# A change to a kernel

A Trainium2 kernel in Tile for eight cores. Each change is traced through the code before it is run; then its result is given, and at the end why.

## The inputs

From the reference program:

~~~python
kernel_name = 'mk_conv_attn_hybrid_d2_conv_nhwc96_61e016'
~~~

The reference program's inputs, by name, type and shape, before any split over the cores:

~~~text
x: bfloat16 [32, 56, 56, 96]
L0_conv_ln_w: bfloat16 [96]
L0_conv_ln_b: bfloat16 [96]
L0_conv_w_in: bfloat16 [96, 384]
L0_conv_b_in: bfloat16 [384]
L0_conv_conv_w: bfloat16 [3, 3, 192, 96]
L0_conv_conv_b: bfloat16 [96]
L1_attn_w1: bfloat16 [192, 96]
L1_attn_bn1_gamma: bfloat16 [192]
L1_attn_bn1_beta: bfloat16 [192]
L1_attn_bn1_mean: bfloat16 [192]
L1_attn_bn1_var: bfloat16 [192]
L1_attn_r: bfloat16 [192, 192]
L1_attn_i: bfloat16 [192, 192]
L1_attn_rb: bfloat16 [192]
L1_attn_ib: bfloat16 [192]
L1_attn_w2: bfloat16 [96, 192]
L1_attn_bn2_gamma: bfloat16 [96]
L1_attn_bn2_beta: bfloat16 [96]
L1_attn_bn2_mean: bfloat16 [96]
L1_attn_bn2_var: bfloat16 [96]
L1_ffn_W1: bfloat16 [384, 96]
L1_ffn_b1: bfloat16 [384]
L1_ffn_W2: bfloat16 [96, 384]
L1_ffn_b2: bfloat16 [96]
~~~

## The kernel

This version passes the check below. Parts that the changes do not touch are left out, as marked.

~~~python
import heapq
from types import SimpleNamespace
import numpy as np
import ml_dtypes
from concourse import mybir
from concourse.libnrt import ArmIdentity
from concourse.kernels.custom_comms.operand import get_peer_info
F32 = mybir.dt.float32
F16 = mybir.dt.float16
BF = mybir.dt.bfloat16
U16 = mybir.dt.uint16
I32 = mybir.dt.int32
ACT = mybir.ActivationFunctionType
ALU = mybir.AluOpType
ET = mybir.EngineType
MAGIC = float(1.5 * 2**31)
P = 112
J = 28
C = 96
H = 192
NS = 28
EPS = 1e-5
def input_shard_spec():
    return {"x": (("core_a", "core_b", "hbm"), None, None, None)}
def _dft_tables():
    N = 3136
# ... lines 27 to 79 left out
NI = 4
class _Buf:
    def __init__(self, tag, make):
        self.tag, self.make, self.users, self.tile, self.slot = tag, make, 0, None, None
    @property
    def t(self):
        if self.tile is None:
            self.tile = self.make()
        return self.tile
SAME, CROSS = 130.0, 200.0
class _Op:
    def __init__(self, engs, fn, deps, alloc, bufs, bias, dma, lag):
        self.engs, self.fn, self.deps, self.alloc, self.bufs = engs, fn, deps, alloc, bufs
        self.bias, self.dma, self.lag = bias, dma, lag
        self.start = self.eng = None
class _Sched:
    def __init__(self, caps):
        self.caps, self.ops, self.last, self.readers, self.bias = caps, [], {}, {}, 0
    def buf(self, tag, make):
        return _Buf(tag, make)
    def add(self, engs, fn, r=(), w=(), alloc=(), dma=None, lag=0):
        deps, bufs = set(), []
        me = len(self.ops)
        for k in r:
            if k in self.last:
                deps.add(self.last[k])
        for k in w:
            if k in self.last:
                deps.add(self.last[k])
            deps.update(self.readers.get(k, ()))
        for k in r:
            self.readers.setdefault(k, []).append(me)
        for k in w:
            self.last[k] = me
            self.readers[k] = []
        for k in {id(b): b for b in [(k[0] if isinstance(k, tuple) else k) for k in (*r, *w)] if isinstance(b, _Buf)}.values():
            bufs.append(k)
            k.users += 1
        deps.discard(me)
        self.ops.append(_Op(engs, fn, deps, alloc, bufs, self.bias, dma, lag))
    def run(self, weight):
        self.weight = weight
        ops, n = self.ops, len(self.ops)
# ... lines 123 to 128 left out
        for i in range(n - 1, -1, -1):
            o = ops[i]
            c = min(c for _, c in o.engs) + o.lag + (2000 + sum(o.dma) if o.dma else 0)
            tail[i] = c + max((tail[s] for s in succ[i]), default=0.0)
        prio = [tail[i] + ops[i].bias for i in range(n)]
        slots = {k: list(range(v)) for k, v in self.caps.items()}
        free, avail, events, done_at = {}, [], [], [0.0] * n
        lanes, dfree = [0.0] * 8, 0.0
        avail = sorted((i for i in range(n) if not left[i]), key=lambda i: -prio[i])
        t, started = 0.0, 0
        def ready(o, e):
            return max((done_at[d] + ops[d].lag + (SAME if ops[d].eng == e else CROSS) for d in o.deps), default=0.0)
        while started < n:
            virt, rest = {}, []
            for i in avail:
                o = ops[i]
                if any(len(slots[b.tag]) < sum(c.tag == b.tag for c in o.alloc) for b in o.alloc):
                    rest.append(i)
                    continue
                best = None
                for e, c in o.engs:
                    rt = ready(o, e)
                    at = max(virt.get(e, 0), free.get(e, 0), t, rt)
                    score = at + c + self.weight.get(e, 0.0) * c
                    if best is None or score < best[0]:
                        best = (score, e, c, at, rt)
                _, e, c, at, rt = best
                if o.dma and lanes[len(o.dma) - 1] > t:
                    at = rt = max(at, lanes[len(o.dma) - 1])
                if at > t:
                    if at == rt:
                        heapq.heappush(events, (at, -1, ""))
                    if max(free.get(e, 0), rt) <= t or rt <= max(virt.get(e, 0), free.get(e, 0), t):
                        virt[e] = at + c
                    rest.append(i)
                    continue
                o.start, o.eng = t, e
                started += 1
                free[e] = end = t + c
                if o.dma:
                    iss = t
                    for d in o.dma:
                        iss += c / len(o.dma)
                        dfree = max(dfree, iss + 650) + d
                        lanes.pop(0)
                        lanes.append(dfree + 900)
                    end = dfree + 900
                for b in o.alloc:
                    b.slot = slots[b.tag].pop(0)
                heapq.heappush(events, (free[e], -1, ""))
                heapq.heappush(events, (end + o.lag + SAME, i, ""))
                done_at[i] = end
            avail = rest
            if started == n:
                break
            assert events, "stuck"
            t = max(t, events[0][0])
            fresh = False
            while events and events[0][0] <= t:
                _, i, kind = heapq.heappop(events)
                if i < 0:
                    continue
                if kind:
                    slots[kind].append(i)
                    continue
                for s in succ[i]:
                    left[s] -= 1
                    if not left[s]:
                        avail.append(s)
                        fresh = True
                for b in ops[i].bufs:
                    b.users -= 1
                    if b.users == 0:
                        heapq.heappush(events, (t + CROSS - SAME, b.slot, b.tag))
            if fresh:
                avail.sort(key=lambda i: -prio[i])
        self.makespan = max(done_at)
        return sorted(range(n), key=lambda i: ops[i].start)
GROUPS = ((0, 16), (16, 12))
BANKS = tuple(range(0, J, 4))
SC = 7
PIECES = [[(0, 28)]] * 3 + [[(0, 16), (16, 8), (24, 4)]]
CAPS = {
    "ps": 8, "xn4": 7, "tT": 3, "hb": 3, "zs": 2, "zl": 2, "za": 2, "zb": 2, "gt": 6, "us": 2, "ul": 2,
    "yT": 4, "qT": 3, "hh": 3, "f1": 3,
}
VARIANTS = [(1000.0 * b, wd, wa) for b in (3, 5, 7, 9, 12, 15) for wd, wa in ((0, 0), (0.5, 0.25), (1, 0.5))]
def _act(n, ap=0):
    return 60 + n / 1.2 + 93 * ap
def _d1(n):
    return 75 + n / 0.96
def _d2(n):
    return 75 + n * 0.53
def _d4(n):
    return 75 + n * 0.265
def _pool(n):
    return 110 + n * 1.94
def _pe(cols):
    return 15 + cols * 0.515
SCALE = [("D", _d1(384)), ("P", _pool(384)), ("A", 920.0)]
NORM = [("D", 2 * _d1(384) + 130), ("P", 2 * _pool(384) + 100), ("A", 1280.0)]
def _plan(S, K, BIAS):
    def ps32():
        return S.buf("ps", lambda: K.psum(F32))
    def ps16():
        return S.buf("ps", lambda: K.psum(F16))
    def wk(tag, shape, dt, nm=None):
        return S.buf(tag, lambda: K.wk.tile(shape, dt, name=nm or tag, tag=nm or tag, bufs=CAPS[tag]))
    def ring(tag):
        b = S.buf(tag, None)
        b.make = lambda: K.rings[tag][b.slot]
        return b
    def evac(out, in_, n, r, w, relu=False, func=None):
        S.add(
            [("A", _act(n)), ("D", _d1(n) + 10)],
            lambda e: K.copy(e, out(), in_(), relu),
            r=r,
            w=w,
        )
    def stats_ops(i, src, key, tag):
        st, rs = K.small(f"st{tag}{i}", [P, J, 3]), K.small(f"rs{tag}{i}", [P, J])
        for b in BANKS:
            def bn(e, b=b):
                stv = st()[:].rearrange("p (a b) s -> p a (b s)", b=2)
                for a in range(b // 2, b // 2 + 2):
                    K.nc.vector.bn_stats(
                        out=stv[:, a, :], in_=src()[:, 2 * a : 2 * a + 2, 0:C].rearrange("p j c -> p c j")
                    )
            S.add([("D", 540)], bn, r=[(key, b)], w=[("st" + tag, i, b)])
        for g, (j0, n) in enumerate(GROUPS):
            S.add(
                [("D", 1560 + 210 * (tag == "c")), ("P", 2800 + 500 * (tag == "c"))],
                lambda e, j0=j0, n=n: K.rsq(e, st(), rs(), j0, n, tag == "c"),
                r=[("st" + tag, i, b) for b in range(j0, j0 + n, 4)],
                w=[("rs" + tag, i, g)],
            )
        return st, rs
    def bc(ap, n):
        return ap.unsqueeze(2).to_broadcast([P, n, C])
    def front(i):
        S.bias = (NI - 1 - i) * BIAS
        xt, hpk = (lambda: K.xt[i]), ("hp", i % 2)
        _, rs1 = stats_ops(i, xt, ("x", i), "a")
        for j0 in BANKS:
            g = 0 if j0 < 16 else 1
            pt, xn = ps16(), wk("xn4", [P, 4, C], F16)
            S.add(
                SCALE,
                lambda e, xn=xn, j0=j0: K.scale(e, xn.t[:], xt(), rs1(), j0, 4),
                r=[("rsa", i, g), (("x", i), j0)],
                w=[xn],
                alloc=[xn],
            )
            S.add(
                [("E", _pe(4 * P))],
                lambda e, pt=pt, xn=xn: K.transposes(pt.t, xn.t, 0, C),
                r=[xn],
# ... lines 286 to 308 left out
        for j0 in BANKS:
            pc = ps32()
            def conv(e, pc=pc, j0=j0):
                first = True
                h = K.hp[i % 2]
                for u in range(j0 - 1, j0 + 5):
                    lo, hi = max(u - 1, j0), min(u + 1, j0 + 3)
                    for ky in range(3):
                        K.nc.tensor.matmul(
                            pc.t[0:P, (lo - j0) * C : (hi + 1 - j0) * C],
                            lhsT=h[:, u + 1, 2 * ky : 2 * ky + P],
                            rhs=K.wc[:, ky, lo - u + 1 : hi - u + 2, :].rearrange("p r c -> p (r c)"),
                            start=first,
                            stop=(u == j0 + 4 and ky == 2),
# ... lines 323 to 327 left out
            S.add(
                [("A", _act(384))],
                lambda e, pc=pc, j0=j0: K.nc.scalar.activation(
                    t1()[:, j0 : j0 + 4, :], pc.t[0:P, 0:384].rearrange("p (j c) -> p j c", c=C), ACT.Silu
                ),
                r=[pc],
# ... lines 334 to 344 left out
        for g, (g0, n) in enumerate(GROUPS):
            zs = wk("zs", [P, 16, H], BF)
            for j0 in range(g0, g0 + n, 4):
                tn = wk("xn4", [P, 4, C], F16)
                S.add(
                    SCALE,
# ... lines 351 to 354 left out
                )
                pt, tT, hb = ps16(), ring("tT"), wk("hb", [P, 4, H], BF)
                S.add(
                    [("E", _pe(4 * P))],
# ... lines 359 to 364 left out
                for k in range(0, 4, 2):
                    ph, pz = ps32(), ps32()
                    def proj(e, ph=ph, tT=tT, k=k):
                        for q in range(2):
                            K.nc.tensor.matmul(
                                ph.t[0:P, q * H : (q + 1) * H],
                                lhsT=tT.t[:, (k + q) * P : (k + q + 1) * P],
                                rhs=K.w1T[:],
                                start=True,
                                stop=True,
                            )
                    S.add([("E", _pe(2 * H))], proj, r=[tT, "w1T", ("ones", "tT")], w=[ph], alloc=[ph])
                    evac(
                        lambda hb=hb, k=k: hb.t[:, k : k + 2, :],
# ... lines 379 to 411 left out
    def spectral(i):
        S.bias = (NI - 1 - i) * BIAS
        for s0 in range(0, NS, SC):
            zl, za, zb, us = (wk("zl", [P, SC, H], BF), ring("za"), wk("zb", [P, SC, H], BF), wk("us", [P, SC, H], BF))
            S.add(
                [("S", 380)],
                lambda e, zl=zl, s0=s0: K.nc.sync.dma_start(out=zl.t[:], in_=K.zrows[i][:, s0 : s0 + SC, :]),
                r=[("zd", i, 0), ("zd", i, 1)],
                w=[zl],
# ... lines 421 to 441 left out
            for si in range(0, SC, 2):
                n = min(2, SC - si)
                gts = []
                for k in range(si, si + n):
                    pg, gt = ps32(), wk("gt", [P, 2, H], BF)
                    gts.append(gt)
                    def step2(e, pg=pg, za=za, zb=zb, k=k, s=s0 + k):
                        for g in range(2):
                            o = pg.t[0:P, g * H : (g + 1) * H]
                            K.nc.tensor.matmul(o, lhsT=K.s2t[:, s, 0, g, :], rhs=za.t[:, k, :], start=True, stop=False)
                            K.nc.tensor.matmul(o, lhsT=K.s2t[0:P, s, 1, g, :], rhs=zb.t[:, k, :], start=False, stop=True)
# ... lines 453 to 468 left out
                def step3(e, pu=pu, gts=gts, s=s0 + si):
                    for k, gt in enumerate(gts):
                        for g in range(2):
                            K.nc.tensor.matmul(
                                pu.t[0:P, k * H : (k + 1) * H],
                                lhsT=K.s3t[:, s + k, g, :],
                                rhs=gt.t[:, g, :],
                                start=(g == 0),
                                stop=(g == 1),
                            )
# ... lines 479 to 486 left out
            S.add(
                [("S", 380)],
                lambda e, us=us, s0=s0: K.nc.sync.dma_start(out=K.urows[i][:, s0 : s0 + SC, :], in_=us.t[:]),
                r=[(us, k) for k in range(0, SC, 2)],
                w=[("ud", i, s0)],
                dma=[870.0],
            )
    def back(i):
        S.bias = (NI - 1 - i) * BIAS
        t1 = lambda: K.t1s[i]
        for g0, n in GROUPS:
            ul = wk("ul", [P, 16, H], BF)
            S.add(
                [("S", 1520)],
# ... lines 501 to 506 left out
            for j0 in range(g0, g0 + n, 4):
# ... lines 508 to 510 left out
                    def step4(e, py=py, ul=ul, o=j0 - g0, hf=hf):
                        for q in range(4):
                            K.nc.tensor.matmul(
                                py.t[0:C, q * P : (q + 1) * P],
                                lhsT=ul.t[:, o + q, hf * C : (hf + 1) * C],
                                rhs=K.d4[:],
                                start=True,
                                stop=True,
                            )
# ... lines 520 to 530 left out
                def outp(e, po=po, yT=yT):
                    for q in range(4):
                        for hf in range(2):
                            K.nc.tensor.matmul(
                                po.t[0:P, q * C : (q + 1) * C],
                                lhsT=yT.t[:, hf, q * P : (q + 1) * P],
                                rhs=K.w2T[:, hf, :],
                                start=(hf == 0),
                                stop=(hf == 1),
                            )
                S.add([("E", _pe(8 * P))], outp, r=[(yT, 0), (yT, 1), "w2T", ("ones", "yT")], w=[po], alloc=[po])
                S.add(
                    [("D", _d1(384))],
                    lambda e, po=po, j0=j0: K.nc.vector.tensor_tensor(
                        out=t1()[:, j0 : j0 + 4, :],
                        in0=t1()[:, j0 : j0 + 4, :],
# ... lines 547 to 553 left out
        for g, (g0, n) in enumerate(GROUPS):
            for j0 in range(g0, g0 + n, 4):
                un = wk("xn4", [P, 4, C], F16)
                S.add(
                    NORM,
                    lambda e, un=un, j0=j0: K.norm(e, un.t[:], t1(), st(), rs(), j0, 4),
                    r=[("rsc", i, g), (("t1", i), j0), ("stc", i, j0)],
                    w=[un],
                    alloc=[un],
                )
                S.add([("D", _d4(384))], lambda e, un=un: K.qmul(un.t[:], un.t[:]), w=[un])
                pt, qT, hh = ps16(), ring("qT"), wk("hh", [128, 3, 4 * P], F16)
                S.add(
                    [("E", _pe(4 * P))],
                    lambda e, pt=pt, un=un: K.transposes(pt.t, un.t, 0, C),
                    r=[un],
                    w=[pt],
                    alloc=[pt, qT, hh],
                )
                evac(lambda qT=qT: qT.t[0:C, :], lambda pt=pt: pt.t[0:C, 0 : 4 * P], 4 * P, [pt], [qT])
                for m in range(3):
                    ph = ps32()
                    S.add(
                        [("E", _pe(4 * P))],
                        lambda e, ph=ph, qT=qT, m=m: K.nc.tensor.matmul(
                            ph.t[:, 0 : 4 * P], lhsT=K.fw1T[:, m, :], rhs=qT.t[:], start=True, stop=True
                        ),
                        r=[qT, "fw1T", ("ones", "qT")],
                        w=[ph],
                        alloc=[ph],
                    )
                    evac(lambda hh=hh, m=m: hh.t[:, m, :], lambda ph=ph: ph.t[:, 0 : 4 * P], 4 * P, [ph], [(hh, m)])
                    S.add(
                        [("D", 260)],
                        lambda e, hh=hh, m=m: K.nc.vector.tensor_scalar(
                            out=hh.t[:, m, :],
                            in0=hh.t[:, m, :],
                            scalar1=K.b1[:, m : m + 1],
                            scalar2=0.0,
                            op0=ALU.add,
                            op1=ALU.max,
                        ),
                        r=["fb"],
                        w=[(hh, m)],
                    )
                S.add([("D", _d4(3 * 4 * P))], lambda e, hh=hh: K.qmul(hh.t[:], hh.t[:]), w=[(hh, m) for m in range(3)])
                pf, f1 = ps32(), wk("f1", [P, 4, C], F16)
                def ffn2(e, pf=pf, hh=hh):
                    for q in range(4):
                        for m in range(3):
                            K.nc.tensor.matmul(
                                pf.t[0:P, q * C : (q + 1) * C],
                                lhsT=hh.t[:, m, q * P : (q + 1) * P],
                                rhs=K.fw2T[:, m, :],
                                start=(m == 0),
                                stop=(m == 2),
                            )
                S.add([("E", _pe(12 * P))], ffn2, r=[(hh, m) for m in range(3)] + ["fw2T"], w=[pf], alloc=[pf, f1])
                evac(
                    lambda f1=f1: f1.t[:], lambda pf=pf: pf.t[0:P, 0:384].rearrange("p (j c) -> p j c", c=C), 384, [pf], [f1]
                )
                S.add(
                    [("D", _d2(384)), ("P", _pool(384))],
                    lambda e, f1=f1: K.eng(e).tensor_tensor(
                        out=f1.t[:], in0=f1.t[:], in1=K.b2[:].unsqueeze(1).to_broadcast([P, 4, C]), op=ALU.add
                    ),
                    r=["fb"],
                    w=[f1],
                )
                S.add(
                    [("D", _d2(384)), ("P", _pool(384))],
                    lambda e, f1=f1, j0=j0: K.eng(e).tensor_tensor(
                        out=K.xt[i][:, j0 : j0 + 4, :], in0=f1.t[:], in1=t1()[:, j0 : j0 + 4, :], op=ALU.add
                    ),
                    r=[f1, (("t1", i), j0)],
                    w=[(("x", i), j0)],
                )
        for k, (j0, n) in enumerate(PIECES[i]):
            part = [(("x", i), b) for b in range(j0, j0 + n, 4)]
            S.add([("P", 700)], lambda e, k=k: K.send(i, k), r=part, w=[("sent", i, k)], lag=2500 + n * 270.0)
            S.add([("S", 380)], lambda e, k=k: K.store(i, k), r=part, w=[("out", i, k)], dma=[150 + 88.0 * n])
            S.bias = -1e6
            for lo, hi in ((1, 3), (3, 5), (5, 7), (7, 8)) if n == J else ((1, 8),):
                S.add(
                    [("S", 850.0)],
                    lambda e, k=k, lo=lo, hi=hi: K.collect(i, k, lo, hi),
                    r=[("sent", i, k)],
                    dma=[(100 + 65.0 * n) * (hi - lo)],
                )
            S.bias = (NI - 1 - i) * BIAS
    def arrive(key, t):
        S.add([("L" + str(key), 1.0)], lambda e: None, w=[key], lag=t)
    def prep():
        nc, A = K.nc, K.pre
        S.bias = NI * BIAS
        V = None if nc is None else nc.vector
        for i in range(NI):
            for b in BANKS:
                arrive((("x", i), b), (3900, 7700, 14300, 18700)[i])
        for k, t in (
            ("ldc", 8600), ("lde", 9700), ("ldb", 14900), ("lda", 16700), ("ldf", 16700), ("ld1", 12000), ("ld2", 27400), ("ld3", 31600)
        ):
            arrive(k, t)
        S.add([("D", 1150)], lambda e: nc.vector.tensor_copy(A.cw16, A.cwb), r=["ldc"], w=["cw16"])
        pwt, pb = S.buf("ps", lambda: K.psum(BF)), ps32()
        def tr(e):
            for h in range(2):
                nc.tensor.transpose(pwt.t[0:C, h * C : (h + 1) * C], A.win[:, h * C : (h + 1) * C], A.idb[0:C, 0:C])
        S.add([("E", 250)], tr, r=["ldc"], w=[pwt], alloc=[pwt])
        def lnbm(e):
            for h in range(2):
                nc.tensor.matmul(
                    pb.t[0:C, h : h + 1], lhsT=A.win[:, h * C : (h + 1) * C], rhs=A.lnb, start=True, stop=True
                )
        S.add([("E", 250)], lnbm, r=["ldc"], w=[pb], alloc=[pb])
        def centre(e):
            V = nc.vector
            for h in range(2):
                V.tensor_tensor(out=A.wf[:, h, :], in0=pwt.t[0:C, h * C : (h + 1) * C], in1=A.lnw, op=ALU.mult)
            V.tensor_reduce(out=A.red, in_=A.wf, axis=mybir.AxisListType.X, op=ALU.add)
            V.tensor_scalar(out=A.red, in0=A.red, scalar1=1.0 / C, scalar2=None, op0=ALU.mult)
            for h in range(2):
                V.tensor_scalar(
                    out=A.w16[:, h, 0:C], in0=A.wf[:, h, :], scalar1=A.red[:, h, :], scalar2=None, op0=ALU.subtract
                )
                V.tensor_tensor(out=A.w16[:, h, C : C + 1], in0=pb.t[0:C, h : h + 1], in1=A.bin[:, h : h + 1], op=ALU.add)
        S.add([("D", 2000)], centre, r=["ldc", pwt, pb], w=["w16"])
        for ky in range(3):
            pw = ps32()
            def comp(e, pw=pw, ky=ky):
                for r in range(3):
                    for h in range(2):
                        nc.tensor.matmul(
                            pw.t[0 : C + 1, r * C : (r + 1) * C],
                            lhsT=A.w16[:, h, :],
                            rhs=A.cw16[:, h, ky * 3 + 2 - r, :],
                            start=(h == 0),
                            stop=(h == 1),
                        )
            S.add([("E", 500)], comp, r=["w16", "cw16"], w=[pw], alloc=[pw])
            S.add(
                [("D", 390), ("A", 320)],
                lambda e, pw=pw, ky=ky: K.copy(
                    e, K.wc[0 : C + 1, ky], pw.t[0 : C + 1, 0 : 3 * C].rearrange("p (r c) -> p r c", r=3), False
                ),
                r=[pw],
                w=[("wc", ky)],
            )
        S.add(
            [("D", 170)],
            lambda e: nc.vector.tensor_tensor(
                out=K.wc[C : C + 1, 1, 1, :], in0=K.wc[C : C + 1, 1, 1, :], in1=A.cb, op=ALU.add
            ),
            r=["lde"],
            w=[("wc", 1)],
        )
        def fold(e, pref, np_, nh):
            eng = K.eng(e)
            g, b, m, v, sc, sh, ve, t = (getattr(A, pref + k) for k in ("gamma", "beta", "mean", "var", "sc", "sh", "ve", "t"))
            eng.tensor_scalar(out=ve, in0=v, scalar1=EPS, scalar2=None, op0=ALU.add)
            K.rsqrt(eng, t, sc, ve, 2)
            eng.tensor_tensor(out=sc, in0=sc, in1=g, op=ALU.mult)
            eng.tensor_tensor(out=sh, in0=m, in1=sc, op=ALU.mult)
            eng.tensor_tensor(out=sh, in0=b, in1=sh, op=ALU.subtract)
        S.add([("D", 2500), ("P", 3600)], lambda e: fold(e, "bn1", C, 2), r=["ldb"], w=["bn1"])
        S.add([("D", 2500), ("P", 3600)], lambda e: fold(e, "bn2", C, 1), r=["ldb"], w=["bn2"])
        def w1op(e):
            V = nc.vector
            V.tensor_reduce(out=A.red1, in_=A.w1, axis=mybir.AxisListType.X, op=ALU.add)
            V.tensor_scalar(out=A.red1, in0=A.red1, scalar1=1.0 / C, scalar2=None, op0=ALU.mult)
            for h in range(2):
                V.tensor_scalar(
                    out=A.w1s[:, h, 0:C],
                    in0=A.w1[:, h, :],
                    scalar1=A.red1[:, h, :],
                    scalar2=A.bn1sc[:, h : h + 1],
                    op0=ALU.subtract,
                    op1=ALU.mult,
                )
                V.tensor_copy(A.w1s[:, h, C : C + 1], A.bn1sh[:, h : h + 1])
        S.add([("D", 1200)], w1op, r=["lda", "bn1"], w=["w1s"])
        def w2op(e):
            V = nc.vector
            V.tensor_scalar(out=A.w2s[:, :, 0:C], in0=A.w2, scalar1=A.bn2sc, scalar2=None, op0=ALU.mult)
            V.tensor_copy(A.w2s[:, 0, C : C + 1], A.bn2sh)
            V.memset(A.w2s[:, 1, C : C + 1], 0.0)
        S.add([("D", 500)], w2op, r=["lda", "bn2"], w=["w2s"])
        for src, dst, nm in (("w1s", "w1T", "w1T"), ("w2s", "w2T", "w2T")):
            pt = ps16()
            def trw(e, pt=pt, src=src):
                for h in range(2):
                    nc.tensor.transpose(pt.t[0 : C + 1, h * C : (h + 1) * C], getattr(A, src)[:, h, :], K.id16[0:C, 0:C])
# ... lines 746 to 754 left out
        S.add(
            [("E", 350)],
            lambda e: nc.tensor.matmul(pab.t[0:P, 0 : 2 * H], lhsT=A.ones, rhs=A.rows, start=True, stop=True),
            r=["lda"],
            w=[pab],
            alloc=[pab],
        )
        evac(lambda: K.ab[:].rearrange("p a h -> p (a h)"), lambda: pab.t[0:P, 0 : 2 * H], 2 * H, [pab], ["ab"])
        S.bias = -50000.0
        for tag in ("tT", "qT", "yT"):
            for k in range(CAPS[tag]):
                S.add(
                    [("P", 850 if tag == "yT" else 450)],
                    lambda e, tag=tag, k=k: K.eng(e).memset(K.rings[tag][k][C:128], 1.0),
                    w=[("ones", tag)],
                )
        S.bias = NI * BIAS
        def quant(e, src, dst):
            nc.vector.tensor_copy(dst, src)
            K.qmul(dst, dst)
        def quantb(e):
            quant(e, A.fb1, A.fb1q)
            nc.vector.tensor_copy(K.b1[:], A.fb1q)
            quant(e, A.fb2, K.b2[:])
        S.add([("D", 500)], lambda e: quant(e, A.fw1, A.fw1q), r=["ldf"], w=["fw1q"])
# ... lines 780 to 782 left out
        def trf(e):
            for g in range(3):
                nc.tensor.transpose(p1.t[0:C, g * 128 : (g + 1) * 128], A.fw1q[:, g * C : (g + 1) * C], K.id16[:, :])
        def trg(e):
            for g in range(3):
                nc.tensor.transpose(
                    p2.t[:, g * C : (g + 1) * C], A.fw2q[:, g * 128 : (g + 1) * 128], K.id16[0:C, 0:C]
                )
# ... lines 791 to 794 left out
    prep()
    for i in range(NI):
        front(i)
        spectral(i)
        back(i)
def _best(K):
    best = None
    for bias, wd, wa in VARIANTS:
        S = _Sched(CAPS)
        _plan(S, K, bias)
        order = S.run({"D": wd, "A": wa})
        if best is None or S.makespan < best[0].makespan:
            best = S, order
    return best
def kernel(tc, ins, outs):
    nc = tc.nc
    out = outs[0]
    ins = {k: v[tuple(slice(None) for _ in v.shape)] for k, v in ins.items()}
    x = ins["x"]
    assert x.shape[0] == NI
    l2p = {ArmIdentity(k, n=128).logical: ArmIdentity(k, n=128).pa for k in range(128)}
    d1n, d4n, s2n, s3n = _dft_tables()
    d1d = nc.inline_tensor(d1n, name="dft1")
    d4d = nc.inline_tensor(d4n, name="dft4")
    s2d = nc.inline_tensor(s2n, name="dft2")
    s3d = nc.inline_tensor(s3n, name="dft3")
    idd = nc.inline_tensor(np.eye(128, dtype=np.float16), name="eye16")
    idbd = nc.inline_tensor(np.eye(128).astype(ml_dtypes.bfloat16), name="eyebf")
    gb = [
        [nc.dram_tensor(f"gather{i}_{k}", [8, P, n * C], BF) for k, (_, n) in enumerate(PIECES[i])] for i in range(NI)
    ]
    NP = sum(len(v) for v in PIECES)
    zd = [nc.dram_tensor(f"zd{p}", [4, J, NS, H], BF) for p in range(NI)]
    ud = [nc.dram_tensor(f"ud{p}", [4, J, NS, H], BF) for p in range(NI)]
    def qmul(out_, in_):
        nc.vector.tensor_scalar(
            out=out_.bitcast(U16), in0=in_.bitcast(U16), scalar1=MAGIC, scalar2=MAGIC, op0=ALU.add, op1=ALU.subtract
        )
    def rsqrt(eng, t, y, v, steps):
        eng.tensor_scalar(
            out=y.bitcast(I32), in0=v.bitcast(I32), scalar1=-0.5, scalar2=float(0x5F3759DF), op0=ALU.mult, op1=ALU.add
        )
        for _ in range(steps):
            eng.tensor_tensor(out=t, in0=y, in1=y, op=ALU.mult)
            if eng is nc.vector:
                eng.scalar_tensor_tensor(out=t, in0=t, scalar=-0.5, in1=v, op0=ALU.mult, op1=ALU.mult)
                eng.scalar_tensor_tensor(out=y, in0=t, scalar=1.5, in1=y, op0=ALU.add, op1=ALU.mult)
            else:
                eng.tensor_tensor(out=t, in0=t, in1=v, op=ALU.mult)
                eng.tensor_scalar(out=t, in0=t, scalar1=-0.5, scalar2=1.5, op0=ALU.mult, op1=ALU.add)
                eng.tensor_tensor(out=y, in0=t, in1=y, op=ALU.mult)
    with (
        tc.sbuf_pool(name="const", bufs=1) as cst,
        tc.sbuf_pool(name="work", bufs=2, reuse_waits="tile") as wk,
        tc.psum_pool(name="psm", bufs=8) as psm,
        tc.collective(
            replica_groups=[list(range(8))], shared_outs=[g[:] for gs in gb for g in gs], sems=NP
        ) as cc,
    ):
        A = SimpleNamespace()
        arenas, off = [], [J * C]
        def carve(name, shape, dt):
            size = int(np.prod(shape[1:])) * (2 if dt == F32 else 1)
            size += size % 2
            if off[0] + size > J * C:
                arenas.append(wk.tile([128, J * C], F16, name=f"arena{len(arenas)}", tag="t1", bufs=NI))
                off[0] = 0
            ap = arenas[-1][0 : shape[0], off[0] : off[0] + int(np.prod(shape[1:])) * (2 if dt == F32 else 1)]
            off[0] += size
            if dt != F16:
                ap = ap.bitcast(dt)
            if len(shape) == 3:
                ap = ap.rearrange("p (a b) -> p a b", a=shape[1])
            elif len(shape) == 4:
                ap = ap.rearrange("p (a b c) -> p a b c", a=shape[1], b=shape[2])
            setattr(A, name, ap)
            return ap
        def load(eng, name, src, shape):
            eng.dma_start(out=carve(name, shape, BF), in_=src)
        xt = [cst.tile([P, J, C], BF, name=f"x{i}") for i in range(NI)]
        def load_x(i):
            nc.sync.dma_start(out=xt[i][:], in_=x[i].rearrange("y (h j) c -> (y h) j c", h=2))
        def const(eng, name, src, shape, dt):
            t = cst.tile(shape, dt, name=name)
            eng.dma_start(out=t[:], in_=src)
            return t
        load_x(0)
        cwv = ins["L0_conv_conv_w"].rearrange("y x (h d) o -> h d (y x) o", h=2)
        carve("cwb", [C, 2, 9, C], BF)
        for h in range(2):
            nc.scalar.dma_start(out=A.cwb[:, h], in_=cwv[h])
        idb = const(nc.scalar, "idb", idbd[:], [128, 128], BF)
        A.idb = idb[:]
        load(nc.scalar, "win", ins["L0_conv_w_in"][:, 0:H], [C, H])
        load(nc.scalar, "lnw", ins["L0_conv_ln_w"].unsqueeze(0).to_broadcast([C, C]), [C, C])
        load(nc.scalar, "lnb", ins["L0_conv_ln_b"].unsqueeze(1), [C, 1])
        load(nc.scalar, "bin", ins["L0_conv_b_in"][0:H].rearrange("(h d) -> d h", h=2), [C, 2])
        cb = cst.tile([C + 1, C], BF, name="cb")
        nc.scalar.dma_start(out=cb[C : C + 1, :], in_=ins["L0_conv_conv_b"].unsqueeze(0))
        A.cb = cb[C : C + 1, :]
        id16 = const(nc.sync, "id16", idd[:], [128, 128], F16)
        load_x(1)
        for pref, nh in (("bn1", 2), ("bn2", 1)):
            for k in ("gamma", "beta", "mean", "var"):
                load(nc.scalar, pref + k, ins[f"L1_attn_{pref}_{k}"].rearrange("(h p) -> p h", p=C), [C, nh])
        load(nc.sync, "w1", ins["L1_attn_w1"].rearrange("(h p) c -> p h c", p=C), [C, 2, C])
        load(nc.sync, "w2", ins["L1_attn_w2"].rearrange("c (h d) -> c h d", h=2), [C, 2, C])
        carve("rows", [1, 2 * H], BF)
        for k, nm in enumerate(("L1_attn_r", "L1_attn_i")):
            nc.sync.dma_start(out=A.rows[:, k * H : (k + 1) * H], in_=ins[nm].flatten()[0 : H * H : H + 1].unsqueeze(0))
        d1 = const(nc.sync, "d1", d1d[:], [P, P], BF)
        load_x(2)
        load(nc.sync, "fw1", ins["L1_ffn_W1"].rearrange("(g p) c -> p g c", p=128), [128, 3, C])
        A.fw1 = A.fw1.rearrange("p g c -> p (g c)")
        load(nc.sync, "fw2", ins["L1_ffn_W2"][:, :], [C, 384])
        load(nc.sync, "fb1", ins["L1_ffn_b1"].rearrange("(g p) -> p g", p=128), [128, 3])
        load(nc.sync, "fb2", ins["L1_ffn_b2"].unsqueeze(0).to_broadcast([P, C]), [P, C])
        load_x(3)
        s2t = const(nc.sync, "s2t", s2d[:], [114, NS, 2, 2, P], BF)
        s3t = const(nc.sync, "s3t", s3d[:], [P, NS, 2, P], BF)
        d4 = const(nc.sync, "d4", d4d[:], [P, P], BF)
        for nm, shape, dt in (
            ("wf", [C, 2, C], F32), ("red", [C, 2, 1], F32), ("w16", [C, 2, C + 1], F16),
            ("bn1sc", [C, 2], F32), ("bn1sh", [C, 2], F32), ("bn1ve", [C, 2], F32), ("bn1t", [C, 2], F32),
            ("bn2sc", [C, 1], F32), ("bn2sh", [C, 1], F32), ("bn2ve", [C, 1], F32), ("bn2t", [C, 1], F32),
            ("red1", [C, 2, 1], F32), ("w1s", [C, 2, C + 1], F16), ("w2s", [C, 2, C + 1], F16), ("ones", [1, P], BF),
        ):
            carve(nm, shape, dt)
        A.cw16, A.fw1q, A.fw2q, A.fb1q = (t.bitcast(F16) for t in (A.cwb, A.fw1, A.fw2, A.fb1))
        wc = cst.tile([128, 3, 3, C], F16, name="wc")
        w1T = cst.tile([128, H], F16, name="w1T")
        w2T = cst.tile([128, 2, C], F16, name="w2T")
        ab = cst.tile([P, 2, H], BF, name="ab")
        b1 = cst.tile([128, 3], F32, name="b1")
        b2 = cst.tile([P, C], F16, name="b2")
        fw1T = cst.tile([128, 3, 128], F16, name="fw1T")
        fw2T = cst.tile([128, 3, C], F16, name="fw2T")
        nc.vector.memset(A.ones, 1.0)
        warm = cst.tile([1, P], BF, name="warm")
        nc.scalar.activation(warm[:], A.ones, ACT.Silu)
        for t in (wc, w1T, w2T, fw1T):
            nc.gpsimd.memset(t[C:128], 0.0)
        hp = []
        for i in range(2):
            t = cst.tile([128, 30, 116], F16, name=f"hp{i}")
            eng = (nc.vector, nc.gpsimd)[i]
            eng.memset(t[:, :, 0:2], 0.0)
            eng.memset(t[:, :, 114:116], 0.0)
            eng.memset(t[:, 0:30:29, 2:114], 0.0)
            eng.memset(t[C:128, 1:29, 2:114], 1.0)
            eng.memset(t[C : C + 1, 29, 2:114:2], 1.0)
            eng.memset(t[C : C + 1, 0, 3:115:2], 1.0)
            hp.append(t)
        rings = {"tT": [], "qT": [], "yT": [], "za": []}
        for k in range(CAPS["tT"]):
            t = cst.tile([128, 4 * P], F16, name=f"tT{k}")
            rings["tT"].append(t)
        for k in range(CAPS["qT"]):
            t = cst.tile([128, 4 * P], F16, name=f"qT{k}")
            rings["qT"].append(t)
        for k in range(CAPS["yT"]):
            t = cst.tile([128, 2, 4 * P], BF, name=f"yT{k}")
            rings["yT"].append(t)
        for k in range(CAPS["za"]):
            t = cst.tile([114, SC, H], BF, name=f"za{k}")
            for row, nm in enumerate(("L1_attn_rb", "L1_attn_ib")):
                nc.sync.dma_start(
                    out=t[P + row : P + row + 1, :, :], in_=ins[nm].unsqueeze(0).unsqueeze(0).to_broadcast([1, SC, H])
                )
            rings["za"].append(t)
        K = SimpleNamespace(
            nc=nc, wk=wk, xt=xt, hp=hp, wc=wc, w1T=w1T, w2T=w2T, d1=d1, d4=d4, s2t=s2t, s3t=s3t, ab=ab,
            fw1T=fw1T, fw2T=fw2T, b1=b1, b2=b2, qmul=qmul, rsqrt=rsqrt, pre=A, id16=id16,
        )
        class _T1:
            made = {}
            def __getitem__(self, i):
                if i not in self.made:
                    self.made[i] = wk.tile([128, J * C], F16, name=f"t1_{i}", tag="t1", bufs=NI)
                return self.made[i][0:P].rearrange("p (j c) -> p j c", c=C)
        K.t1s = _T1()
        _T1.made = {}
        K.zrows = [z[:].rearrange("q n s f -> (q n) s f") for z in zd]
        K.urows = [u[:].rearrange("q j s f -> (q j) s f") for u in ud]
        K.psum = lambda dt: psm.tile([128, 512 if dt == F32 else 1024], dt, name="ps", tag="ps")
        made = {}
        def small(name, shape):
            def get():
                if name not in made:
                    made[name] = cst.tile(shape, F32, name=name)
                return made[name]
            return get
        def copy(e, out_, in_, relu):
            if e == "A":
                nc.scalar.activation(out_, in_, ACT.Relu if relu else ACT.Copy)
            elif relu:
                nc.vector.tensor_scalar(out=out_, in0=in_, scalar1=0.0, scalar2=None, op0=ALU.max)
            else:
                nc.vector.tensor_copy(out_, in_)
        def rsq(e, st, rs, j0, n, shift):
            eng = K.eng(e)
            y, mean = rs[:, j0 : j0 + n], st[:, j0 : j0 + n, 1]
            ve = wk.tile([P, 16], F32, name="lnve", tag="lnve", bufs=4)
            t = wk.tile([P, 16], F32, name="lnt", tag="lnt", bufs=4)
            eng.tensor_scalar(
                out=ve[:, 0:n], in0=st[:, j0 : j0 + n, 2], scalar1=1.0 / C, scalar2=EPS, op0=ALU.mult, op1=ALU.add
            )
            rsqrt(eng, t[:, 0:n], y, ve[:, 0:n], 2)
            if shift:
                off = st[:, j0 : j0 + n, 0]
                if e == "D":
                    eng.scalar_tensor_tensor(out=off, in0=mean, scalar=-1.0, in1=y, op0=ALU.mult, op1=ALU.mult)
                else:
                    eng.tensor_tensor(out=off, in0=mean, in1=y, op=ALU.mult)
                    eng.tensor_scalar(out=off, in0=off, scalar1=-1.0, scalar2=None, op0=ALU.mult)
        def scale(e, out_, src, rs, j0, n):
            if e == "A":
                for k in range(n):
                    nc.scalar.activation(out_[:, k, :], src[:, j0 + k, :], ACT.Copy, scale=rs[:, j0 + k : j0 + k + 1])
            else:
                r = rs[:, j0 : j0 + n].unsqueeze(2).to_broadcast([P, n, C])
                K.eng(e).tensor_tensor(out=out_, in0=src[:, j0 : j0 + n, :], in1=r, op=ALU.mult)
        def norm(e, out_, src, st, rs, j0, n):
            if e == "A":
                for k in range(n):
                    j = j0 + k
                    nc.scalar.activation(
                        out_[:, k, :], src[:, j, :], ACT.Identity, bias=st[:, j, 0:1], scale=rs[:, j : j + 1]
                    )
            else:
                m, r = (v.unsqueeze(2).to_broadcast([P, n, C]) for v in (st[:, j0 : j0 + n, 1], rs[:, j0 : j0 + n]))
                K.eng(e).tensor_tensor(out=out_, in0=src[:, j0 : j0 + n, :], in1=m, op=ALU.subtract)
                K.eng(e).tensor_tensor(out=out_, in0=out_, in1=r, op=ALU.mult)
        def transposes(pt, src, j0, rows):
            for q in range(4):
                nc.tensor.transpose(pt[0:rows, q * P : (q + 1) * P], src[:, j0 + q, 0:rows], id16[0:P, 0:P])
        def store_z(i, zs, g0, n):
            for q in range(4):
                nc.sync.dma_start(
                    out=zd[i][q, g0 : g0 + n, :, :].rearrange("n s f -> s n f"), in_=zs[q * NS : (q + 1) * NS, 0:n, :]
                )
        def load_u(i, ul, g0, n):
            for q in range(4):
                nc.sync.dma_start(
                    out=ul[q * NS : (q + 1) * NS, 0:n, :], in_=ud[i][q, g0 : g0 + n, :, :].rearrange("j s f -> s j f")
                )
        def store(i, k):
            j0, n = PIECES[i][k]
            o = out[i].rearrange("y (h j) c -> (y h) j c", h=2)
            nc.sync.dma_start(out=o[:, j0 : j0 + n, :], in_=xt[i][:, j0 : j0 + n, :])
        base_slot = [sum(len(v) for v in PIECES[:i]) for i in range(NI)]
        def send(i, k):
            j0, n = PIECES[i][k]
            flat = xt[i][:, j0 : j0 + n, :].rearrange("p j c -> p (j c)")
            for arm in tc.SwitchCoreId([ET.Pool], n=128):
                rank = arm.logical % 8
                base = arm.logical - rank
                if rank:
                    root = l2p[base]
                    pi = get_peer_info(arm.pa, root)
                    cc.remote_dma(
                        gb[i][k][rank],
                        flat,
                        remote_sem=cc.sems[base_slot[i] + k],
                        pid=root.pnc,
                        routing_id=root.rid,
                        dma_engine_mask=pi.peer_dma_mask,
                    )
                elif i == 0 and k == 0:
                    cc.wait_entry_barrier(synchronizes=[])
        def collect(i, k, lo, hi):
            j0, n = PIECES[i][k]
            for arm in tc.SwitchCoreId([ET.Pool, ET.SP], n=128):
                rank = arm.logical % 8
                base = arm.logical - rank
                if rank == 0:
                    if lo == 1:
                        tot = sum(get_peer_info(l2p[base + r], arm.pa).peer_dma_mask.bit_count() for r in range(1, 8))
                        cc.wait_inc(cc.sems[base_slot[i] + k], tot, acquire=[gb[i][k][:]])
                    o = out[NI * lo + i : NI * (hi - 1) + i + 1 : NI].rearrange("r y (h j) c -> r (y h) (j c)", h=2)
                    nc.sync.dma_start(out=o[:, :, j0 * C : (j0 + n) * C], in_=gb[i][k][lo:hi])
        engines = {"A": nc.scalar, "D": nc.vector, "P": nc.gpsimd}
        K.eng = lambda e: engines[e]
        K.scale, K.norm = scale, norm
        K.rings, K.small, K.copy, K.rsq, K.transposes = rings, small, copy, rsq, transposes
        K.store_z, K.load_u, K.store, K.send, K.collect = store_z, load_u, store, send, collect
        S, order = _best(K)
        with tc.manual_schedule(engines={ET.PE, ET.Activation, ET.DVE, ET.Pool, ET.SP}):
# ... lines 1083 to 1085 left out
~~~

## The check

Each version is built for the chip and then run in the instruction-level simulator with its race detector on. The run must end, and the outputs must be finite and agree with the reference within bounds. A version can fail by a data race, a semaphore race, a deadlock, NaN or inf, wrong values, a read of memory that it has not written, or a refusal by the build. The simulator fills memory that was never written with NaN and refuses most reads of bytes that still belong to an earlier tile. Tile gives a tile its slot at its first write; tiles of one tag take their slots in the order in which the code first writes them, while other ready work may be reordered; a deadlock over slots is found when the kernel is built.

## Change 1, to the kernel above

~~~diff
--- before.py
+++ after.py
@@ -207,7 +207,7 @@
 GROUPS = ((0, 16), (16, 12))
 BANKS = tuple(range(0, J, 4))
 SC = 7
-PIECES = [[(0, 28)]] * 3 + [[(0, 16), (16, 8), (24, 4)]]
+PIECES = [[(0, 28)], [(0, 16), (16, 12)], [(0, 16), (16, 12)], [(0, 12), (12, 8), (20, 8)]]
 CAPS = {
     "ps": 8, "xn4": 7, "tT": 3, "hb": 3, "zs": 2, "zl": 2, "za": 2, "zb": 2, "gt": 6, "us": 2, "ul": 2,
     "yT": 4, "qT": 3, "hh": 3, "f1": 3,
@@ -632,12 +632,13 @@
             part = [(("x", i), b) for b in range(j0, j0 + n, 4)]
             S.add([("P", 700)], lambda e, k=k: K.send(i, k), r=part, w=[("sent", i, k)], lag=2500 + n * 270.0)
             S.add([("S", 380)], lambda e, k=k: K.store(i, k), r=part, w=[("out", i, k)], dma=[150 + 88.0 * n])
-            S.bias = -1e6
-            for lo, hi in ((1, 3), (3, 5), (5, 7), (7, 8)) if n == J else ((1, 8),):
+            S.bias = -1e6 + NI - i
+            for lo, hi in ((1, 3), (3, 5), (5, 7), (7, 8)) if n == J else ((1, 4), (4, 8)) if n > 12 else ((1, 8),):
                 S.add(
                     [("S", 850.0)],
                     lambda e, k=k, lo=lo, hi=hi: K.collect(i, k, lo, hi),
                     r=[("sent", i, k)],
+                    w=[("all", i, k)],
                     dma=[(100 + 65.0 * n) * (hi - lo)],
                 )
             S.bias = (NI - 1 - i) * BIAS
@@ -878,6 +879,10 @@
             t = cst.tile(shape, dt, name=name)
             eng.dma_start(out=t[:], in_=src)
             return t
+        warm = cst.tile([1, 2 * P], BF, name="warm")
+        A.ones = warm[:, 0:P]
+        nc.vector.memset(A.ones, 1.0)
+        nc.scalar.activation(warm[:, P : 2 * P], A.ones, ACT.Silu)
         load_x(0)
         cwv = ins["L0_conv_conv_w"].rearrange("y x (h d) o -> h d (y x) o", h=2)
         carve("cwb", [C, 2, 9, C], BF)
@@ -890,13 +895,13 @@
         load(nc.scalar, "lnb", ins["L0_conv_ln_b"].unsqueeze(1), [C, 1])
         load(nc.scalar, "bin", ins["L0_conv_b_in"][0:H].rearrange("(h d) -> d h", h=2), [C, 2])
         cb = cst.tile([C + 1, C], BF, name="cb")
-        nc.scalar.dma_start(out=cb[C : C + 1, :], in_=ins["L0_conv_conv_b"].unsqueeze(0))
+        nc.sync.dma_start(out=cb[C : C + 1, :], in_=ins["L0_conv_conv_b"].unsqueeze(0))
         A.cb = cb[C : C + 1, :]
         id16 = const(nc.sync, "id16", idd[:], [128, 128], F16)
         load_x(1)
         for pref, nh in (("bn1", 2), ("bn2", 1)):
             for k in ("gamma", "beta", "mean", "var"):
-                load(nc.scalar, pref + k, ins[f"L1_attn_{pref}_{k}"].rearrange("(h p) -> p h", p=C), [C, nh])
+                load(nc.sync, pref + k, ins[f"L1_attn_{pref}_{k}"].rearrange("(h p) -> p h", p=C), [C, nh])
         load(nc.sync, "w1", ins["L1_attn_w1"].rearrange("(h p) c -> p h c", p=C), [C, 2, C])
         load(nc.sync, "w2", ins["L1_attn_w2"].rearrange("c (h d) -> c h d", h=2), [C, 2, C])
         carve("rows", [1, 2 * H], BF)
@@ -917,7 +922,7 @@
             ("wf", [C, 2, C], F32), ("red", [C, 2, 1], F32), ("w16", [C, 2, C + 1], F16),
             ("bn1sc", [C, 2], F32), ("bn1sh", [C, 2], F32), ("bn1ve", [C, 2], F32), ("bn1t", [C, 2], F32),
             ("bn2sc", [C, 1], F32), ("bn2sh", [C, 1], F32), ("bn2ve", [C, 1], F32), ("bn2t", [C, 1], F32),
-            ("red1", [C, 2, 1], F32), ("w1s", [C, 2, C + 1], F16), ("w2s", [C, 2, C + 1], F16), ("ones", [1, P], BF),
+            ("red1", [C, 2, 1], F32), ("w1s", [C, 2, C + 1], F16), ("w2s", [C, 2, C + 1], F16),
         ):
             carve(nm, shape, dt)
         A.cw16, A.fw1q, A.fw2q, A.fb1q = (t.bitcast(F16) for t in (A.cwb, A.fw1, A.fw2, A.fb1))
@@ -929,9 +934,6 @@
         b2 = cst.tile([P, C], F16, name="b2")
         fw1T = cst.tile([128, 3, 128], F16, name="fw1T")
         fw2T = cst.tile([128, 3, C], F16, name="fw2T")
-        nc.vector.memset(A.ones, 1.0)
-        warm = cst.tile([1, P], BF, name="warm")
-        nc.scalar.activation(warm[:], A.ones, ACT.Silu)
         for t in (wc, w1T, w2T, fw1T):
             nc.gpsimd.memset(t[C:128], 0.0)
         hp = []
~~~

### Trace

1. Hunks in the diff's order.
 - `PIECES`: image 0 keeps one piece, images 1 and 2 get (0,16),(16,12), and image 3 gets (0,12),(12,8),(20,8). This touches `gb`, `NP`, `base_slot`, `cc.sems`, `send`, `store` and `collect`.
 - The collect loop: bias `-1e6 + NI - i`, a new split ((1,4),(4,8)) for n > 12, and a new write key `("all", i, k)`.
 - `warm` becomes [1, 2P] and is made before `load_x(0)`. `A.ones` is its first half, and the memset and Silu move with it.
 - The `cb` load moves from the scalar queue to sync.
 - The eight bn vector loads move from scalar to sync.
 - `("ones", [1, P], BF)` leaves the carve list.
 - The old memset, `warm` tile and activation are removed.

2. Do the pieces cover each image once? Image 1: 0..15 and 16..27. Image 3: 0..11, 12..19, 20..27. `part` steps by 4 from j0: (0,12) gives banks 0, 4, 8; (12,8) gives 12, 16; (20,8) gives 20, 24. Every value is in `BANKS` (0, 4, ..., 24), which are the keys written by the final add, `w=[(("x", i), j0)]`. Piece (12,8) straddles the GROUPS edge at 16, but its keys are per bank, so it waits for bank 12 of group 0 and bank 16 of group 1. No column is sent before its add.

3. Do the semaphores and DRAM buffers match? `NP = sum(len(v) ...)` is 1+2+2+3 = 8 (it was 6). `sems=NP` gives eight, and `shared_outs` lists eight gather tensors. `base_slot` is 0, 1, 3, 5, so image 3's last piece uses index 7, in range. Shapes come from the same table: piece (1,0) is [8,112,1536], (1,1) is [8,112,1152], (3,1) is [8,112,768]. `flat` in `send` is [112, n*96], the same as `gb[i][k][rank]`. Each piece has its own semaphore, so no two streams share a count. Two more semaphores are small against the 256 on the core, of which some are reserved.

4. Can collect (4,8) read before the data has landed? Only `lo == 1` executes `cc.wait_inc(..., tot, acquire=[gb[i][k][:]])`. For n = 16 the parts are (1,4), which waits, and (4,8), which does not. In the plan both read `("sent", i, k)` and now both write `("all", i, k)`. `add` puts `self.last[k]` in the deps of the second, so its start is strictly later and `sorted(... ops[i].start)` emits it later. The acquire names the whole of `gb[i][k]`, rows 4..7 included, so the later read in program order follows the acquired write. Image 0 walks the same path with (1,3),(3,5),(5,7),(7,8), where the new key turns priority order into a dependency.

5. Are the split ranges complete and in bounds? (1,4) takes rows 1, 2, 3 and (4,8) takes rows 4 to 7. For image 2, `out[NI*4+2 : NI*7+2+1 : NI]` is 18, 22, 26, 30, four rows against `gb[lo:hi]` of four. For (1,4) it is 6, 10, 14, three rows. For n = 12 and 8 the branch (1,8) takes seven rows and includes the wait. Destination columns j0*C..(j0+n)*C match n*C of the source. The core's own `store` writes `out[i]`, images 0..3, while collects write from 4 up, so no bytes meet.

6. Can the new key or the extra pieces hang the planner or the cores? The dependency runs only from an earlier collect to a later one, so the graph stays acyclic. Collects hold no slots. On a device, rank 0 waits for peers' sends; a peer's `send` arm waits on nothing produced by a collect. A remaining question is whether rank 0 can reach collect(1,0) before `cc.wait_entry_barrier`, which sits in send(0,0). send(0,0) carries bias 3*BIAS and a tail through four chained collects, while send(1,0) carries 2*BIAS and a shorter chain. Its inputs are also a whole image of higher-bias work ahead, so image 0 comes first in any plausible plan. Parts of `run`, `front`, `conv`, `spectral` and `back` are left out, so the exact schedule cannot be reproduced.

7. Does the altered schedule upset slots? The `CAPS` are unchanged and an op with `alloc` starts only when `len(slots[b.tag])` suffices. The new ops allocate nothing; they only change the times on P and S. Tile's slots for the tags in `CAPS` are therefore under the same bound as before.

8. Who writes `A.ones` before its reads? `nc.vector.memset(A.ones, 1.0)` writes `warm[:, 0:P]`; Silu then reads those bytes and writes `warm[:, P:2*P]`. The halves are disjoint: bytes 0..223 and 224..447 of partition 0. The matmul `lhsT=A.ones, rhs=A.rows` reads the first half much later. Both operands are bf16 at partition 0 with shapes [1,112] and [1,384]. Tile orders DVE to ACT and DVE to PE through the tile's accesses. `A` exists at that point because `A = SimpleNamespace()` precedes it, and no later `carve("ones")` overwrites the name.

9. Does dropping the carve disturb the arenas? Arena 0: cwb 1728, win 192, lnw 96, lnb 2, bin 2, bn 8 + 8, w1 192 and w2 192 make 2420; rows (384) would pass 2688, so arena 1 starts. Arena 1: 384+288+384+4+96 = 1156, then 384+4+194+16+8+4+194+194 reaches 2154; ones would have ended at 2266. Two arenas either way, so tag `t1` with four buffers sees the same sequence of arena0, arena1 and then t1 tiles. Arena 1 merely loses some accesses.

10. Space: `warm` grows from 224 to 448 bytes per partition. The printed SBUF tiles come to about 184 KiB of the roughly 208 KiB usable, so it fits.

11. Are the moved loads legal and ordered? `cb` and the bn vectors are bf16 to bf16 copies, with no cast, and the Trainium skill's DMA page makes plain copies legal on SP as on ACT. Queue order is not completion order, but the readers (`K.wc` add, `fold`) go through tracked tiles and get semaphore waits. The `arrive` times are only planning estimates. The memset-to-Silu dependency of the removed lines moved along with them.

12. Weighing: nothing found fails on any schedule. The riskiest new access is collect (4,8) reading `gb[i][k]` without its own wait; `acquire=[gb[i][k][:]]` in the first part, together with `w=[("all", i, k)]`, closes it. A residue of doubt lies in the changed plan, whose exact order cannot be traced. The forecast is a pass.

Verdict before the run: it passes the check (chance of passing: 87 in 100).

### Result

The version passed the check.

## Why change 1 passed

A near version failed with a data race:

~~~text
concourse.bass_interp.WorkerRaceCondition: Worker process crashed during simulation: 1 (exit code 1)
Worker 1 raised bass_rust.RaceCondition: Multi-core race on gather1_0: prior op issued by core 5, current op issued by core 0 (detected on core 0)
READ(gather1_0) without proper synchronization with prior op WRITE(gather1_0) that updates collective_1_88 to 8, but this READ only waited on collective_1_88 >= 0. The current op is SDMA packets on HWDGE queue of SP (qSPDynamicHW) engines 0,1,2,3 (#134 on engine 0).
[cut]
~~~

From that version to this one:

~~~diff
--- before.py
+++ after.py
@@ -639,4 +639,5 @@
                     lambda e, k=k, lo=lo, hi=hi: K.collect(i, k, lo, hi),
                     r=[("sent", i, k)],
+                    w=[("all", i, k)],
                     dma=[(100 + 65.0 * n) * (hi - lo)],
                 )
~~~

The riskiest place is the split of a 16-column piece. `collect` declares the count only `if lo == 1`, so `collect(1, 0, 4, 8)` reads `gb[1][0]` with no declaration of its own. `cc.wait_inc` here executes nothing itself; it makes this core's later accesses to the `acquire=` buffers wait, not its earlier ones. The (4,8) part is therefore safe only if emitted after the (1,4) part. `w=[("all", i, k)]` ensures that: `add` makes each collect depend on the previous writer of that key, and emission sorts by `start`.

Without the key, priority decides. The tails are 850 + 2000 + 3·1140 = 6270 for (1,4) and 850 + 2000 + 4·1140 = 7410 for (4,8), at equal bias, so (4,8) goes first. The near run's message fits: a read of `gather1_0` on core 0 against core 5's write, having waited only for `collective_1_88 >= 0`. Its queue used engines 0,1,2,3, which suits four outer rows rather than three, so the (4,8) part is very likely the reader.

The original kernel's split had equal tails for (1,3), (3,5), (5,7) and a smaller one for (7,8), so a stable sort kept the waiting part first. The deciding rule comes from the code and the declared meaning of `cc.wait_inc`.

On a chip. No chip run of this version is shown, and a pass in the simulator leaves that open.

The trace in hindsight. Step 4 decided it: it saw that only the `lo == 1` part declares the wait and that the new key orders the other part behind it. It did not compute the tails, 6270 against 7410, which show that the key is necessary and not merely tidy.

Step 7 is false in "they only change the times on P and S": `tail[i]` carries the extra collects back to earlier ops, and `_best` picks a variant by makespan, so priorities and starts on every engine may shift. Its slot conclusion, for the tags in `CAPS`, still rests on the `slots` test.

Step 6 partly guessed, with some lines of `run` and of the plan left out; the pass settles its doubt for this schedule in the simulator only.

To carry over. When a list-scheduled kernel splits a read into parts and only one part declares the semaphore wait, compute the parts' priorities: unequal sizes can emit an undeclared part first unless a dependency orders it after the declaring one.
